# A change to a kernel

A Trainium2 kernel in raw Bass. Each change is traced through the code before it is run; then its result is given, and at the end why.

## The inputs

From the reference program:

~~~python
kernel_name = 'mk_xattn_ffn_d1_seqx_r8_f8f17d'
~~~

The reference program's inputs, by name, type and shape:

~~~text
x: float32 [2, 256, 256]
ctx_512: float32 [2, 512, 64]
L0_xattn_Wq: float32 [2048, 256]
L0_xattn_w_kc_q: float32 [16, 128, 192]
L0_xattn_w_kc_kv: float32 [16, 128, 64]
L0_xattn_W_qr: float32 [16, 192, 64]
L0_xattn_W_kr: float32 [16, 64, 64]
L0_xattn_Wo: float32 [256, 2048]
L0_ffn_gate_weight: float32 [32, 256]
L0_ffn_e_score_correction_bias: float32 [32]
L0_ffn_w1: float32 [32, 128, 256]
L0_ffn_w3: float32 [32, 128, 256]
L0_ffn_w2: float32 [32, 256, 128]
L0_ffn_ws1: float32 [128, 256]
L0_ffn_ws3: float32 [128, 256]
L0_ffn_ws2: float32 [256, 128]
~~~

## The kernel

This version passes the check below. Parts that the changes do not touch are left out, as marked.

~~~python
from contextlib import ExitStack
import numpy as np
import concourse.bass as bass
from concourse import mybir
ALU = mybir.AluOpType
ACT = mybir.ActivationFunctionType
AX = mybir.AxisListType
F32 = mybir.dt.float32
F32R = mybir.dt.float32r
U32 = mybir.dt.uint32
BF16 = mybir.dt.bfloat16
P = 128
B, S, D = 2, 256, 256
L, DC = 512, 64
H, K, R, CQ = 16, 128, 64, 192
T = B * S
TT = T // P
ND = D // P
LC = L // P
HALF = CQ // 2
E, G, GE, TOPG, TOPK, I = 32, 4, 8, 2, 4, 128
SCALE = 2.5
EPS = 1e-5
HG = 4
NG = H // HG
NPG = HG // 2
NP = H // 2
NQT = 3
TAIL = 2 * HALF - P
REST = HALF - TAIL
WM = HG * (D + CQ)
WG = NPG * NQT * P + NPG * P
WN = HG * (DC + D)
WGRP = WM + WG + WN
TILES = H * B * (S // P)
TPG = TILES // NG
WE = 2 * ND * I + D
# ... lines 38 to 41 left out
NG_U = NU - DIR
XG, XS, YS, GS = 4, 4, 4, 4
NK = TT * TOPK
C_LT, C_ONE, C_IOTA, C_PAD, C_VAL, C_TS, C_TI, C_END = 0, P, P + E, P + E + BLK, P + 2 * E + BLK, P + 2 * E + BLK + NK, \
    P + 3 * E + BLK + NK, P + 4 * E + BLK + NK
C_OV, C_END = C_END, C_END + E
C_ST, C_EX, C_DG, C_END = C_END, C_END + E, C_END + 2 * E, C_END + 3 * E
CODE_TAKEN, CODE_EXPERT, CODE_OWN = 1 << 20, 8192, 4096
LOWEST, KILLED, GONE = -3.0e38, -3.1e38, 3.0e38
SPL_M = 3
GRPS = TILES // 4
QR, PR = 3, 4
# ... lines 54 to 60 stand in the diff
        def sem(name):
            return stack.enter_context(nc.semaphore(name))
        x_sb = sb("x_sb", [P, TT, D])
        xn = sb("xn", [P, TT, D])
        xnT = sb("xnT", [P, 2, ND, T], F32R)
        nmat = sb("nmat", [P, NP, D])
        rope = sb("rope", [P, NQT, 2, S])
        rtmp = sb("rtmp", [P, 4, T])
        kdup = sb("kdup", [P, 2, B * L], F32R)
        prob = sb("prob", [P, 3, L])
        pT = sb("pT", [P, PR, LC, S])
        ctmp = sb("ctmp", [P, 2, S])
        ctT = sb("ctT", [P, NP, T])
        kv = sb("kv", [P, B * LC, DC])
        kvr = sb("kvr", [P, B * LC, 2, DC])
        kvtab = sb("kvtab", [P, LC, 2, DC])
        ident = sb("ident", [P, P])
        iota = sb("iota", [P, E])
        gateT = sb("gateT", [P, ND, E])
# ... lines 80 to 89 left out
        g8 = sb("g8", [P, TT, G, 8])
# ... lines 91 to 124 left out
        def sb_early(name, shape, dt=F32):
            return early.enter_context(nc.sbuf_tensor(name, shape, dt))
        wring = sb_early("wring", [P, 2 * WGRP])
        msplit = sb_early("msplit", [P, SPL_M * 2 * WE], F32R)
        abuf = sb_early("abuf", [P, 2, 2 * NQT, T])
        roped = sb_early("roped", [P, NPG, NQT, T])
        qsp = sb_early("qsp", [P, QR, 2, T], F32R)
        gmat = sb_early("gmat", [P, NPG, NQT, P])
# ... lines 133 to 139 stand in the diff
        r_ps = bank[3:5]
        n_ps = (bank[2], bank[5])
        gsum_ps = bank[2][:, 0:E]
        o_ps = bank[0:2]
        lgT_ps = bank[7][:, 0:P]
        g_ps = bank[6][:, 0:P]
        sh_ps = bank[0:2]
        sy_ps = (bank[2], bank[5])
        rank_ps = bank[6][:, 0:TT * E]
        base_ps = bank[3][:, 0:E]
        incl_ps = bank[3][0:E, E:2 * E]
        eo_ps = bank[4][0:E, 0:E]
        cnt_ps = bank[7][0:E, 0:E]
        inv_ps = bank[7][0:BLK, 0:2 * NU]
        xt_ps = bank[3]
        hu_ps = bank[0:2]
        gt_ps = bank[6]
        acc_ps = (bank[4], bank[7])
        sw_ps = bank[7][0:BLK, D:D + 2 * DIR]
        yu_ps = (bank[2], bank[5])
        def half_of(g):
            return (g % 2) * WGRP
        def wq(g, i, dc):
            a = half_of(g) + i * (D + CQ) + dc * P
            return wring[:, a:a + P]
        def wkcq(g, i):
            a = half_of(g) + i * (D + CQ) + D
            return wring[:, a:a + CQ]
        def wqrT(g, j, k):
            a = half_of(g) + WM + (j * NQT + k) * P
            return wring[:, a:a + P]
        def wkrT(g, j):
            a = half_of(g) + WM + NPG * NQT * P + j * P
            return wring[:, a:a + P]
        def wkv(g, i):
            a = half_of(g) + WM + WG + i * DC
            return wring[:, a:a + DC]
        def woT(g, i):
            a = half_of(g) + WM + WG + HG * DC + i * D
            return wring[:, a:a + D]
        m_v = msplit[:, 0:2 * ND * NPG * NQT * P].rearrange("p (s d j k n) -> p s d j k n", s=2, d=ND, j=NPG, k=NQT)
        moe = kvtab[:, :, :, :].rearrange("p n a c -> p (n a c)")
        rt_flat = rtmp[:, :, :].rearrange("p a t -> p (a t)")
        w_shared = rt_flat[:, 0:WE]
        xT_f = kvr[:, :, :, :].rearrange("p n a c -> p (n a c)").rearrange("p (d t) -> p d t", d=ND)
        xraw_T = pT[:, :, :, :].rearrange("p r c s -> p (r c s)")[:, 0:ND * T].rearrange("p (d t) -> p d t", d=ND)
# ... lines 186 to 189 left out
        ones = xnT[:, :, :, :].rearrange("p a d t -> p (a d t)")
# ... lines 191 to 195 left out
        xg = rope[:, :, :, :].rearrange("p k a s -> p (k a) s")
        xTu = nmat[:, 0:XS, :].rearrange("p r (d q) -> p r d q", d=ND)
        yu = nmat[:, XS:XS + YS, :]
# ... lines 199 to 202 left out
        one_hot = kdup[:, :, :].rearrange("p a t -> p (a t)").rearrange("p (r i t) -> p r i t", r=2, i=2)
        yd = xnT[:, :, :, :].rearrange("p a d t -> p (a d t)").rearrange("p (r i a d) -> p r i a d", r=2, i=2, a=2)
        tokens = rt_flat[:, 2 * T:3 * T]
        w_both = ct_flat[:, 6 * T:6 * T + 2 * NK * DIR].rearrange("p (s i e) -> p s i e", s=2, e=DIR)
        y4 = ctT[:, :, :].rearrange("p n t -> p (n t)").rearrange("p (t k d) -> p t k d", t=TT, k=TOPK)
        iota_both = moe[:, C_OV:C_EX].rearrange("p (s e) -> p s e", s=2)
        iota_ex, diag_e = moe[:, C_EX:C_DG], moe[0:E, C_DG:C_END]
# ... lines 210 to 215 stand in the diff
            return ap.bitcast(F32)
        d_x = sem("d_x"); d_kv = sem("d_kv"); d_const = sem("d_const"); d_rope = sem("d_rope"); d_gate = sem("d_gate")
        d_wm = [[sem(f"d_wm{i}_{j}") for j in range(HG)] for i in range(2)]
        d_wg = [sem(f"d_wg{i}") for i in range(2)]
# ... lines 220 to 230 left out
        kT_mm = sem("kT_mm"); kT_hi = sem("kT_hi"); kT_lo = sem("kT_lo")
        wk_full = sem("wk_full"); wk_out = sem("wk_out"); m_lo = sem("m_lo")
        rope_a = sem("rope_a"); rope_p = sem("rope_p")
# ... lines 234 to 248 left out
        xt_mm = sem("xt_mm"); xt_ev = sem("xt_ev"); hu_mm = sem("hu_mm"); su_done = sem("su_done"); gu_done = sem("gu_done")
        gt_mm = sem("gt_mm"); gt_ev = sem("gt_ev"); yu_mm = sem("yu_mm"); yu_ev = sem("yu_ev")
        fill_in = sem("fill_in"); q_own = sem("q_own"); q_swap = sem("q_swap")
        d_iota = sem("d_iota"); w_one = sem("w_one"); sw_mm = sem("sw_mm"); sw_done = sem("sw_done")
# ... lines 253 to 259 stand in the diff
        ]
        def steps(t):
# ... lines 262 to 274 stand in the diff
        Q_DONE = [[max(use(g, kind, j) for kind in "ABC") + 1 for j in range(NPG)] for g in range(NG)]
        def await_out(eng, t):
            n, r = divmod(t, 4)
            k = len([i for i in range(r + 1) if i in BY_V])
            if r + 1 > k or n:
                eng.wait_ge(t_out, (4 - len(BY_V)) * n + r + 1 - k)
# ... lines 281 to 287 stand in the diff
            rest = [m_v[:, s, :, j, 2, :].rearrange("p d (a i n) -> p d a i n", a=2, i=2)[:, :, :, hd, :] for s in range(2)]
            return [(own[0], own[1], src[:, :, :, 0:TAIL]), (rest[0], rest[1], src[:, :, :, TAIL:HALF])]
        block = stack.enter_context(nc.Block())
        def rope_tile(eng, link, g, j, k, scratch):
            if g >= 1:
                eng.wait_ge(wk_full, use(g - 1, "RP"[j], 2) + 1)
            own, other = abuf[:, j, k, :], abuf[:, j, NQT + k, :]
            cos = rope[:, k, 0, :].unsqueeze(1).to_broadcast([P, B, S])
            sin = rope[:, k, 1, :].unsqueeze(1).to_broadcast([P, B, S])
            t0, t1 = rtmp[:, scratch, :], rtmp[:, scratch + 1, :]
            eng.tensor_tensor(t0.rearrange("p (b s) -> p b s", b=B), own.rearrange("p (b s) -> p b s", b=B), cos, ALU.mult)
            link(eng.tensor_tensor(t1.rearrange("p (b s) -> p b s", b=B), other.rearrange("p (b s) -> p b s", b=B), sin,
                                   ALU.mult))
            return eng.tensor_tensor(roped[:, j, k, :], t0, t1, ALU.add)
        def await_roped(eng, p, k):
            if (p, k) in BY_DVE:
                eng.wait_ge(rope_a, BY_DVE.index((p, k)) + 1)
            else:
                eng.wait_ge(rope_p, BY_POOL.index((p, k)) + 1)
        def await_ropes(eng):
            eng.wait_ge(rope_p, len(BY_POOL))
            if BY_DVE:
                eng.wait_ge(rope_a, len(BY_DVE))
        @block.sync
        def _(sp):
            sp.dma_start(x_sb[:, :, :], x).then_inc(d_x, 16)
            def load_group(g, part):
                if part[0] == "m":
                    a, n, s = int(part[1]) * (D + CQ), D + CQ, d_wm[g % 2][int(part[1])]
                else:
                    a, n, s = {"g": (WM, WG, d_wg[g % 2]), "n": (WM + WG, WN, d_wn[g % 2])}[part]
                sp.dma_start(wring[:, half_of(g) + a:half_of(g) + a + n], w_attn[g, :, a:a + n]).then_inc(s, 16)
            load_group(0, "m0")
            sp.dma_start(ident[:, :], ident_in).then_inc(d_const, 16)
            for i in range(1, HG):
                load_group(0, f"m{i}")
# ... lines 324 to 329 stand in the diff
                load_group(1, part)
            sp.dma_start(gateT[:, :, :], w_gate).then_inc(d_gate, 16)
            sp.dma_start(bias[:, :], gate_bias).then_inc(d_gate, 16)
            sp.dma_start(iota[:, :], iota_in).then_inc(d_gate, 16)
            sp.wait_ge(kv_roped, 1)
            sp.dma_start(moe[:, 0:C_END], moe_c).then_inc(d_moe, 16)
            for g in range(2, NG):
                sp.wait_ge(wk_full, N_DONE[g - 2])
                for part in ("m0", "m1", "m2", "m3", "g", "n"):
                    load_group(g, part)
            def load_expert(e):
                sp.dma_start(wall[:, e * WE:(e + 1) * WE], w_exp[e]).then_inc(d_ws, 16)
            held = 0
            for n, end in enumerate((WGRP, 2 * WGRP, 2 * WGRP + SPL_M * 2 * WE, 2 * WGRP + SPL_M * 2 * WE + 4 * NQT * T)):
                if n == 0:
                    sp.wait_ge(wk_full, N_DONE[NG - 2])
                elif n == 1:
                    sp.wait_ge(wk_full, N_DONE[NG - 1])
                elif n == 2:
                    sp.wait_ge(wk_full, max(*Q_DONE[NG - 1], N_DONE[NG - 1]))
                else:
                    await_ropes(sp)
# ... lines 352 to 354 left out
            sp.wait_ge(q_lo, NP)
            sp.dma_start(w_shared, w_sh).then_inc(d_sh, 16)
            while (held + 1) * WE <= 2 * WGRP + SPL_M * 2 * WE + 4 * NQT * T + NPG * NQT * T:
                load_expert(held)
                held += 1
            sp.wait_ge(s_mm, TILES)
            sp.dma_start(tokens, iota_t).then_inc(d_iota, 16)
# ... lines 362 to 364 left out
            for tt in range(TT):
                sp.wait_ge(x2_n, tt + 1)
                sp.dma_start(xn_dram[tt * P:(tt + 1) * P, :], xn[:, tt, :]).then_inc(d_xn[tt], 16)
            for j in range(NG_U // 2):
                sp.wait_ge(yu_ev, j + 1)
                r = 2 * j % YS
                sp.dma_start(y_dram[2 * j * P:(2 * j + 2) * P, :].rearrange("(r p) d -> p r d", r=2), yu[:, r:r + 2, :]) \
                  .then_inc(d_yu[j % (YS // 2)], 16)
            for tt in range(TT):
                sp.wait_ge(fin, tt + 1)
                sp.dma_start(out[tt * P:(tt + 1) * P, :], x_sb[:, tt, :]).then_inc(d_out, 16)
            sp.wait_ge(d_out, 16 * TT)
        @block.tensor
        def _(pe):
            def split3(out_ap, a_hi, a_lo, b_hi, b_lo, first, last):
                pe.matmul(out_ap, a_hi, b_hi, start=first, stop=False)
                pe.matmul(out_ap, a_hi, b_lo, start=False, stop=False)
                return pe.matmul(out_ap, a_lo, b_hi, start=False, stop=last)
            def fill(n):
                for _ in range(n):
# ... lines 385 to 410 stand in the diff
                if kind in "MGABCN":
                    u = use(g, kind, i)
                    bank_free(u)
# ... lines 414 to 431 stand in the diff
                    k = "ABC".index(kind)
                    if u == use(0, "A", 0):
                        first_turned(u)
# ... lines 435 to 441 stand in the diff
                    j = "RP".index(kind)
# ... lines 443 to 455 stand in the diff
                elif kind == "X":
                    pe.wait_ge(d_const, 16)
                    for tt in range(TT):
                        pe.wait_ge(ln_xn, tt + 1)
                        for dc in range(ND):
                            mm = pe.transpose(t_ps[dc][:, tt * P:(tt + 1) * P], xn[:, tt, dc * P:(dc + 1) * P], ident[:, :])
                    mm.then_inc(xT_mm, 1)
# ... lines 463 to 473 stand in the diff
                        mm = pe.matmul(o_ps[tt // 2][:, (tt % 2) * D:(tt % 2 + 1) * D], ctT[:, i, tt * P:(tt + 1) * P],
                                       nmat[:, i, :], start=(i == 0 and tt % 2 == 0), stop=(i == NP - 1 and tt % 2 == 1),
                                       skip_group_check=True)
                        if i == NP - 1 and tt % 2 == 1:
                            mm.then_inc(o_mm, 1)
                elif kind == "S":
                    for tt in range(TT):
                        pe.matmul(o_ps[tt // 2][:, (tt % 2) * D:(tt % 2 + 1) * D], ident[:, :], x_sb[:, tt, :],
                                  start=False, stop=False, skip_group_check=True)
            def scores(t):
                n, hh, st = t // 4, (t // 2) % 2, t % 2
                p, b = divmod(n, 2)
# ... lines 486 to 491 stand in the diff
                pe.matmul(s_ps[t % 3][:, :], q, kdup[:, 0, b * L:(b + 1) * L], start=True, stop=False)
                pe.matmul(s_ps[t % 3][:, :], q, kdup[:, 1, b * L:(b + 1) * L], start=False, stop=True) \
                  .then_inc(s_mm, 1)
            def transposes(t):
# ... lines 496 to 498 left out
                for lc in range(LC):
                    mm = pe.transpose(t_ps[t % 2][:, lc * P:(lc + 1) * P], probs[t % 4][:, lc * P:(lc + 1) * P],
                                      ident[:, :])
                mm.then_inc(t_mm, 1)
            def quotients(n):
                pe.wait_ge(s_wide, n + 1)
                for st in range(2):
                    mm = pe.transpose(pv_ps[:, S + st * P:S + (st + 1) * P], wide[:, n % 2, st, :], ident[:, :])
                mm.then_inc(r_mm, 1)
            def attend(n):
# ... lines 509 to 512 left out
                for lc in range(LC):
                    for hh in range(2):
                        mm = pe.matmul(pv_ps[hh * DC:(hh + 1) * DC, 0:S], kvr[:, b * LC + lc, 0, :],
                                       pT[:, (2 * n + hh) % PR, lc, :], start=(lc == 0), stop=(lc == LC - 1))
                        if lc == LC - 1:
                            mm.then_inc(pv_mm, 1)
            pe.wait_ge(fill_in, 1)
            for s in PROLOGUE:
# ... lines 521 to 646 left out
            pe.transpose(g_ps, lgT, ident[:, :]).then_inc(lg_mm, 1)
# ... lines 648 to 694 left out
            for j in range(NU // 2 + 3):
# ... lines 696 to 709 left out
                elif j - 3 >= NG_U // 2:
                    combine(j - 3 - NG_U // 2)
                if 2 <= j < NU // 2 + 1:
                    out_rows(j - 2)
        @block.scalar
        def _(act):
# ... lines 716 to 721 stand in the diff
                if kind == "M":
                    if g >= 1:
                        act.wait_ge(wk_full, Q_DONE[g - 1][i // 2])
                    parts = m_parts(u, i)
                    for dst, _, src in parts[:-1]:
                        act.copy(dst, src)
                    act.copy(parts[-1][0], parts[-1][2]).then_inc(wk_out, 1)
# ... lines 729 to 751 stand in the diff
                    act.wait_ge(xT_mm, 1)
                    for dc in range(ND):
                        act.copy(xnT[:, 0, dc, :], t_ps[dc][:, :]).then_inc(xT_hi, 1)
# ... lines 755 to 761 stand in the diff
                    act.wait_ge(t_mm, t - 3)
                act.activation(probs[t % 4], s_ps[t % 3][:, :], ACT.Exp, bias=nmax[:, t:t + 1],
                               accum_out=psum_e[:, t:t + 1]).then_inc(s_exp, 1)
            def prob_out(t):
                hb = t // 2
                act.wait_ge(t_mm, t + 1)
                if hb >= PR:
                    act.wait_ge(pv_mm, 2 * ((hb - PR) // 2) + 2)
                act.copy(pT[:, hb % PR, :, (t % 2) * P:(t % 2 + 1) * P],
                         t_ps[t % 2][:, :].rearrange("p (c q) -> p c q", c=LC)).then_inc(t_out, 1)
            def quotient_rows(n):
# ... lines 773 to 775 left out
                act.copy(ctmp[:, n % 2, :], pv_ps[:, S:2 * S]).then_inc(c_half, 1)
            for s in PROLOGUE:
# ... lines 778 to 796 left out
            for k in range(TT // 2):
                act.wait_ge(o_mm, k + 1)
                act.copy(x_sb[:, 2 * k:2 * k + 2, :].rearrange("p t d -> p (t d)"), o_ps[k][:, :]).then_inc(x1_done, 1)
            for k in range(TT // 2):
                act.wait_ge(y_mm, k + 1)
                act.copy(xraw_T[:, :, k * 2 * P:(k + 1) * 2 * P], r_ps[k][:, :].rearrange("p (d q) -> p d q", d=ND)).then_inc(y_fa, 1)
# ... lines 803 to 813 left out
            for k in range(TT // 2):
                act.wait_ge(n_mm, k + 1)
                act.copy(xT_f[:, :, k * 2 * P:(k + 1) * 2 * P], n_ps[k][:, :].rearrange("p (d q) -> p d q", d=ND)).then_inc(n_ev, 1)
# ... lines 817 to 824 left out
            def x_evict(j):
# ... lines 826 to 829 left out
                act.copy(xTu[:, r:r + 2, :, :].rearrange("p r d q -> p (r d q)"), xt_ps[:, :]).then_inc(xt_ev, 1)
            def gT_evict(j):
# ... lines 832 to 835 left out
                act.copy(gTu[:, r:r + 2, :].rearrange("p r n -> p (r n)"), gt_ps[:, 0:2 * P]).then_inc(gt_ev, 1)
# ... lines 837 to 862 left out
        def _(dve):
            links = [0]
            def link(ins):
                links[0] += 1
                ins.then_inc(chain_v, 1)
                dve.wait_ge(chain_v, links[0])
            def norm_rows(o, got, signal):
                dve.wait_ge(got, 1)
                link(dve.reciprocal(rstd[:, o:o + TT, 0], std[:, o:o + TT, 0]))
                for tt in range(TT):
                    dve.tensor_scalar(xn[:, tt, :], x_sb[:, tt, :], mv[:, o + tt, 0:1], rstd[:, o + tt, :],
                                      ALU.subtract, ALU.mult).then_inc(signal, 1)
# ... lines 875 to 880 left out
            dve.wait_ge(d_x, 16)
            for tt in range(TT):
                last = dve.bn_stats(stat[:, tt, :], x_sb[:, tt, :])
            link(last)
# ... lines 885 to 916 stand in the diff
                        dve.wait_ge(xT_hi, dc + 1)
                        dve.tensor_tensor(xnT[:, 1, dc, :], t_ps[dc][:, :], f(xnT[:, 0, dc, :]), ALU.subtract) \
                           .then_inc(xT_lo, 1)
# ... lines 920 to 926 stand in the diff
                dve.tensor_reduce(nmax[:, t:t + 1], s_ps[t % 3][:, :], AX.X, ALU.max, negate=True).then_inc(s_max, 1)
            def inverse(n):
                dve.wait_ge(s_exp, 4 * n + 4)
                dve.reciprocal(rsum[:, 4 * n:4 * n + 4], psum_e[:, 4 * n:4 * n + 4]).then_inc(s_inv, 1)
# ... lines 931 to 933 left out
                dve.tensor_copy(wide[:, n % 2, :, :].rearrange("p s (h d) -> p s h d", h=2),
                                rsum[:, 4 * n:4 * n + 4].rearrange("p (h s) -> p s h", h=2).unsqueeze(3).to_broadcast([P, 2, 2, DC])) \
                   .then_inc(s_wide, 1)
            def prob_out(t):
                hb = t // 2
                dve.wait_ge(t_mm, t + 1)
                if hb >= PR:
                    dve.wait_ge(pv_mm, 2 * ((hb - PR) // 2) + 2)
                dve.tensor_copy(pT[:, hb % PR, :, (t % 2) * P:(t % 2 + 1) * P],
                                t_ps[t % 2][:, :].rearrange("p (c q) -> p c q", c=LC)).then_inc(t_outv, 1)
            def ctx(n):
# ... lines 945 to 947 left out
                dve.tensor_tensor(ctT[:, p, b * S:(b + 1) * S], pv_ps[:, 0:S], ctmp[:, n % 2, :], ALU.mult).then_inc(c_sum, 1)
            for s in PROLOGUE:
# ... lines 950 to 971 left out
            dve.scalar_tensor_tensor(gateT[:, :, :], gsum_ps.unsqueeze(1).to_broadcast([P, ND, E]), -1.0 / D, gateT[:, :, :],
                                     ALU.mult, ALU.add).then_inc(gate_c, 1)
# ... lines 974 to 983 left out
            dve.scalar_tensor_tensor(shift[:, :, 0], mv[:, TT:2 * TT, 0], -1.0, rstd[:, TT:2 * TT, 0], ALU.mult, ALU.mult).then_inc(rs_done, 1)
# ... lines 985 to 987 left out
            dve.tensor_tensor(sfc[:, :, :], g_ps.rearrange("p (t e) -> p t e", t=TT), rstd[:, TT:2 * TT, :].to_broadcast([P, TT, E]),
                              ALU.mult).then_inc(lg_n, 1)
# ... lines 990 to 1030 left out
            def slots():
# ... lines 1032 to 1034 left out
                dve.tensor_scalar(over[0:E, 2, :], over[0:E, 1, :], -8388608.0, 0.0, ALU.add, ALU.max).then_inc(ov_done, 1)
# ... lines 1036 to 1040 left out
                dve.tensor_tensor(found[0:E, :], iota[0:E, :], incl_ps, ALU.is_ge).then_inc(cmp_done, 1)
# ... lines 1042 to 1047 left out
                dve.tensor_scalar(eo[0:E, :], eo_ps, float(E - 1), float(WE), ALU.min, ALU.mult).then_inc(eo_done, 1)
# ... lines 1049 to 1051 left out
                for tt in range(TT):
                    ks = slice(tt * TOPK, (tt + 1) * TOPK)
                    dve.tensor_tensor(hot_both[:, :, ks, :], iota_both.unsqueeze(2).to_broadcast([P, 2, TOPK, E]),
                                      key[:, :, ks].unsqueeze(3).to_broadcast([P, 2, TOPK, E]), ALU.is_equal).then_inc(hot_done, 1)
                link(dve.tensor_scalar(pickr[:, :], picki[:, :], BLK - 1, None, ALU.bitwise_and))
                for tt in range(TT):
                    ks = slice(tt * TOPK, (tt + 1) * TOPK)
                    dve.tensor_tensor(one_r[:, ks, :], iota_b.unsqueeze(1).to_broadcast([P, TOPK, BLK]),
                                      pickr[:, ks].unsqueeze(2).to_broadcast([P, TOPK, BLK]), ALU.is_equal).then_inc(r_done, 1)
# ... lines 1061 to 1073 left out
            def weight_ones():
                tw = topw[:, 1, :, :].rearrange("p t k -> p (t k)")
                dve.tensor_tensor(w_both, hot_both[:, :, :, NG_U:NU],
                                  tw.unsqueeze(1).unsqueeze(3).to_broadcast([P, 2, NK, DIR]), ALU.mult).then_inc(w_one, 1)
# ... lines 1078 to 1090 left out
            def weighted_rows(p):
# ... lines 1092 to 1096 left out
                for i in range(2):
                    last = dve.scalar_tensor_tensor(yd[:, p % 2, i, 1, :], yu_ps[j % 2][:, i * D:(i + 1) * D], wslot[:, 2 * p + i:2 * p + i + 1],
# ... lines 1099 to 1106 left out
            def tables():
# ... lines 1108 to 1110 left out
                for n in range(2):
                    dve.scalar_tensor_tensor(idx[n * BLK:(n + 1) * BLK, :], inv_ps[:, n * NU:(n + 1) * NU], -1.0,
                                             empty[:, n * NU:(n + 1) * NU], ALU.add, ALU.add).then_inc(idx_done, 1)
            def gated(j):
# ... lines 1115 to 1117 left out
                dve.tensor_tensor(gu[:, :, :], hu_ps[j % 2][:, :].rearrange("p (r n) -> p r n", r=2)[:, :, I:2 * I], su[:, :, :],
                                  ALU.mult).then_inc(gu_done, 1)
# ... lines 1120 to 1132 left out
            dve.tensor_tensor(sh_g, sh_ps[1][:, :], sh_s, ALU.mult).then_inc(sh_gated, 1)
# ... lines 1134 to 1156 left out
            def add_sum(tt):
                dve.wait_ge(acc_end, tt // 2 + 1)
                return dve.tensor_tensor(x_sb[:, tt, :], acc_ps[tt // 2][:, (tt % 2) * D:(tt % 2 + 1) * D], x_sb[:, tt, :], ALU.add)
# ... lines 1160 to 1166 left out
            dve.scalar_tensor_tensor(x_sb[:, TT - 1, :], y4[:, TT - 1, TOPK - 1, :], topw[:, 0, TT - 1, TOPK - 1:TOPK], x_sb[:, TT - 1, :],
                                     ALU.mult, ALU.add).then_inc(fin, 1)
        @block.gpsimd
        def _(pool):
            links = [0]
            def link(ins):
                links[0] += 1
                ins.then_inc(chain_p, 1)
                pool.wait_ge(chain_p, links[0])
            pool.wait_ge(d_kv, 32)
            hd = DC // 2
            for b in range(B):
                rows = slice(b * LC, (b + 1) * LC)
                pool.tensor_tensor(kvr[:, rows, 0, :], kv[:, rows, :], kvtab[:, :, 0, :], ALU.mult)
                pool.tensor_tensor(kvr[:, rows, 1, 0:hd], kv[:, rows, hd:DC], kvtab[:, :, 1, 0:hd], ALU.mult)
                link(pool.tensor_tensor(kvr[:, rows, 1, hd:DC], kv[:, rows, 0:hd], kvtab[:, :, 1, hd:DC], ALU.mult))
            link(pool.tensor_tensor(kvr[:, :, 0, :], kvr[:, :, 0, :], kvr[:, :, 1, :], ALU.add))
            pool.tensor_copy(kvr[:, :, 1, :], kvr[:, :, 0, :]).then_inc(kv_roped, 1)
            def ropes(g, j):
                p = NPG * g + j
# ... lines 1187 to 1197 stand in the diff
            pool.wait_ge(d_moe, 16)
            pool.tensor_copy(lower_b[:, :], lower).then_inc(const_b, 1)
            def gather(u):
                if u >= XG:
                    pool.wait_ge(xt_mm, (u - XG) // 2 + 1)
                pool.indirect_dma_start(xg[:, u % XG, :], None, xn_dram, bass.IndirectOffsetOnAxis(idx[:, u:u + 1], 0)) \
                    .then_inc(d_xg[u % XG], 16)
            def collect(tt, k):
                i = tt * TOPK + k
                pool.indirect_dma_start(y4[:, tt, k, :], None, y_dram, bass.IndirectOffsetOnAxis(place[:, i:i + 1], 0)) \
# ... lines 1208 to 1230 left out
    return np.repeat(np.sin(f), 2, axis=-1), np.repeat(np.cos(f), 2, axis=-1)
# ... lines 1232 to 1235 left out
def kernel(x, ctx_512, L0_xattn_Wq, L0_xattn_w_kc_q, L0_xattn_w_kc_kv, L0_xattn_W_qr, L0_xattn_W_kr, L0_xattn_Wo,
# ... lines 1237 to 1245 left out
    w_attn = np.zeros((NG, P, WGRP), f32)
    wq = a(L0_xattn_Wq).reshape(NG, HG, K, D)
    wkcq = a(L0_xattn_w_kc_q).reshape(NG, HG, K, CQ)
    w_attn[:, :, 0:WM] = np.concatenate([wq, wkcq], axis=3).transpose(0, 2, 1, 3).reshape(NG, K, WM)
    wqr, wkr = a(L0_xattn_W_qr), a(L0_xattn_W_kr)
    rows = tile_rows()
    for g in range(NG):
        for j in range(NPG):
            for k in range(NQT):
                for i in range(2):
                    own = np.nonzero(rows[k][:, 0] == i)[0]
                    w_attn[g, i * R:(i + 1) * R, WM + (j * NQT + k) * P + own] = \
                        wqr[g * HG + 2 * j + i, rows[k][own, 1], :]
        for j in range(NPG):
            for i in range(2):
                col = WM + NPG * NQT * P + j * P + i * DC
                w_attn[g, i * R:(i + 1) * R, col:col + DC] = wkr[g * HG + 2 * j + i].T
    o = WM + WG
    w_attn[:, :, o:o + HG * DC] = a(L0_xattn_w_kc_kv).reshape(NG, HG, K, DC).transpose(0, 2, 1, 3).reshape(NG, K, HG * DC)
    w_attn[:, :, o + HG * DC:] = a(L0_xattn_Wo).T.reshape(NG, HG, K, D).transpose(0, 2, 1, 3).reshape(NG, K, HG * D)
    gate_l = c(a(L0_ffn_gate_weight).T.reshape(ND, P, E).transpose(1, 0, 2))
    bias_l = c(np.broadcast_to(a(L0_ffn_e_score_correction_bias), (P, E)))
    def expert(w1, w3, w2):
        up = np.stack([w.transpose(0, 2, 1).reshape(-1, ND, P, I) for w in (w1, w3)], 3)
        return np.concatenate([up.transpose(0, 2, 1, 3, 4).reshape(-1, P, 2 * ND * I), w2.transpose(0, 2, 1)], axis=2)
    w_exp = expert(a(L0_ffn_w1), a(L0_ffn_w3), a(L0_ffn_w2))
    w_sh = expert(a(L0_ffn_ws1)[None], a(L0_ffn_ws3)[None], a(L0_ffn_ws2)[None])[0]
    sin_q, cos_q = rope_tables(S, CQ)
    rope_q = np.zeros((P, NQT, 2, S), f32)
    for k in range(NQT):
# ... lines 1276 to 1281 stand in the diff
    ident = np.eye(P, dtype=f32)
    iota = c(np.broadcast_to(np.arange(E, dtype=f32), (P, E)))
    moe_c = np.zeros((P, C_END), f32)
    moe_c[:, C_LT:C_ONE] = np.triu(np.ones((P, P), f32), 1) + CODE_TAKEN * np.eye(P, dtype=f32)
    moe_c[:, C_ONE:C_IOTA] = 1.0
    moe_c[:, C_IOTA:C_PAD] = np.arange(BLK)
    row = np.arange(P)[:, None]
    moe_c[:, C_PAD:C_VAL] = 1 + (np.arange(NU) * P + row) % T
    tk = np.arange(NK)
    moe_c[:, C_VAL:C_TS] = (tk // TOPK) * P + row + 1
    moe_c[0:E, C_TS:C_TI] = np.triu(np.ones((E, E), f32), 1)
    moe_c[0:E, C_TI:C_OV] = np.triu(np.ones((E, E), f32))
    moe_c[:, C_OV:C_ST] = BLK * (1 + np.arange(E))
    moe_c[:, C_ST:C_EX] = CODE_TAKEN + CODE_OWN + CODE_EXPERT * np.arange(E)
    moe_c[:, C_EX:C_DG] = CODE_EXPERT * np.arange(E)
# ... lines 1297 to 1303 stand in the diff
    xn_dram = nc.dram_tensor("xn_rows", (T, D), F32, kind="Internal").ap()
    y_dram = nc.dram_tensor("y_rows", (NG_U * P, D), F32, kind="Internal").ap()
    out = nc.dram_tensor("out_rows", (T, D), F32, kind="ExternalOutput").ap()
    build(nc, *aps, xn_dram, y_dram, out)
    r = run_bass_kernel_spmd(nc, [{f"in_{n}": v for n, v in arrays.items()}], core_ids=[0])
    return r.results[0]["out_rows"].reshape(B, S, D)
~~~

## The check

Each version is built for the chip and then run in the instruction-level simulator with its race detector on. The run must end, and the outputs must be finite and agree with the reference within bounds. A version can fail by a data race, a semaphore race, a deadlock, NaN or inf, wrong values, a read of memory that it has not written, or a refusal by the build. The simulator fills memory that was never written with NaN and refuses most reads of bytes that still belong to an earlier tile. The race detector takes semaphore waits and drains, with what follows from them, as order. Queue order serves between TensorE's matmuls and transposes, except in the row-tile case below; on another engine it does not order a compute instruction's write after an earlier compute instruction's read, whatever the distance. It also counts as data races, when nothing orders them, two engines on one PSUM bank and 32-partition quadrant, reads included; two matmuls from different row tiles of one tiling mode into one bank and quadrant; and two Pool instructions in which different Q7 cores both read or both write the same 16 partitions, the cores being counted from each operand's start partition. A wait on an engine's compute instruction covers its earlier compute instructions. Most reads of SBUF or PSUM bytes last written under another tensor's name are refused, padding included.

## Change 1, to the kernel above

~~~diff
--- before.py
+++ after.py
@@ -54,7 +54,7 @@
 LOOK, ALAG, CLAG = 2, 5, 7
 PACE = 3
 BY_V = (1, 3)
-def build(nc, x, ctx_kv, w_attn, w_gate, gate_bias, w_exp, rope_q, rope_kv, ident_in, iota_in, w_sh, moe_c, iota_t, xn_dram, y_dram, out):
+def build(nc, x, ctx_kv, w_attn, w_gate, gate_bias, w_exp, rope_q, rope_x, rope_kv, ident_in, iota_in, w_sh, moe_c, iota_t, xn_dram, y_dram, out):
     with ExitStack() as stack:
         def sb(name, shape, dt=F32):
             return stack.enter_context(nc.sbuf_tensor(name, shape, dt))
@@ -133,7 +133,7 @@
         early.close()
         wall = sb("wall", [P, E * WE])
         bank = [stack.enter_context(nc.psum_tensor(f"bank{i}", [P, 512], F32)) for i in range(8)]
-        work = bank[0:2]
+        shared = bank[0:2]
         s_ps = bank[2:5]
         t_ps = bank[5:7]
         pv_ps = bank[7]
@@ -210,6 +210,7 @@
         lower, ones_e, iota_b = moe[:, C_LT:C_ONE], moe[:, C_ONE:C_IOTA], moe[:, C_IOTA:C_PAD]
         pad_row, val_row = moe[:, C_PAD:C_VAL], moe[:, C_VAL:C_TS]
         tri_s, tri_i = moe[0:E, C_TS:C_TI], moe[0:E, C_TI:C_OV]
+        rope_turn = pT[:, PR - 1, 0:2, :]
         probs = [prob[:, 0, :], prob[:, 1, :], prob[:, 2, :], xn[:, 0:2, :].rearrange("p t d -> p (t d)")]
         wide = xn[:, 2:4, :].rearrange("p t (s m) -> p t s m", s=2)
         def f(ap):
@@ -253,7 +254,7 @@
         acc_end = sem("acc_end"); oh_done = sem("oh_done"); yd_hi = sem("yd_hi"); acc_mm = sem("acc_mm")
         fin = sem("fin")
         PLAN = [
-            {2: "M0", 3: "M1", 4: "-P0 -P1 -P2 A0", 5: "-N0 -N1", 6: "B0", 7: "C0 G0", 8: "M2 M3", 9: "A1 G1", 10: "B1 R0 R1 R2", 11: "C1", 13: "N0", 15: "P0 P1 P2"},
+            {0: "-B1 -C1", 1: "-z1 -G1", 2: "M0", 3: "M1", 4: "-P0 -P1 -P2 A0", 5: "-N1", 6: "B0", 7: "C0 G0", 8: "M2 M3", 9: "A1 G1", 10: "B1 R0 R1 R2", 11: "C1", 13: "N0", 15: "P0 P1 P2"},
             {0: "-N1", 3: "M0 M1", 6: "A0 B0 M2", 7: "G0 M3 C0", 9: "z0 A1 B1", 10: "R0 R1 R2", 11: "C1", 12: "G1", 14: "P0 P1", 15: "P2 N0"},
             {1: "-N1", 2: "M0", 3: "M1", 6: "A0 B0", 7: "M2 C0", 8: "G0 M3", 10: "A1 B1", 11: "R0 R1 R2 C1", 13: "N0", 14: "G1", 15: "N1"},
             {0: "-P0 -P1 -P2", 2: "O0 O1 O2 O3", 8: "O4", 11: "S0", 15: "O5 O6"},
@@ -262,13 +263,21 @@
             g = t // TPG
             for s in PLAN[g].get(t % TPG, "").split():
                 yield (g, s[1], int(s[2])) if s[0] == "-" else (g + 1, s[0], int(s[1]))
-        PROLOGUE = [(0, s[0], int(s[1])) for s in "W6 M0 M1 W1 X0 E0 W3 A0 B0 x0 G0 C0 M2 W5 z0 M3 R0 K0 R1 R2 A1 B1 C1 G1".split()]
+        PROLOGUE = [(0, s[0], int(s[1])) for s in "W6 M0 M1 W1 X0 M2 E0 W1 A0 x0 B0 C0 z0 M3 G0 K0 R0 N0 R1 R2 A1".split()]
         SEQ = PROLOGUE + [s for t in range(TILES) for s in steps(t)]
         USED = [s for s in SEQ if s[1] in "MGABCN" or (s[1] in "RP" and s[2] == NQT - 1)]
         USE = {s: u for u, s in enumerate(USED)}
         BY_DVE = [(NPG * g + i, "xyz".index(kind)) for g, kind, i in SEQ if kind in "xyz"]
         BY_POOL = [(p, k) for p in range(NP) for k in range(NQT) if (p, k) not in BY_DVE]
-        TURNED = [s for s in USED if s[1] in "ABC"]
+        AHEAD = ((0, "A", 0), (0, "C", 0), (0, "C", 1))
+        TURNED = [s for s in USED if s[1] in "ABC" and s not in AHEAD]
+        OWN_BANK = {(0, "M", 2): 2, (0, "M", 3): 3, (0, "C", 0): 4}
+        SHARED = [s for s in USED if s not in OWN_BANK]
+        def work(u):
+            s = USED[u]
+            return bank[OWN_BANK[s]] if s in OWN_BANK else shared[SHARED.index(s) % 2]
+        def out_count(u):
+            return len([s for s in USED[:u + 1] if s not in AHEAD])
         def use(g, kind, i):
             return USE[g, kind, i]
         N_DONE = [max(use(g, kind, i) for kind, i in (("N", 1), ("M", HG - 1), ("G", 1))) + 1 for g in range(NG)]
@@ -281,7 +290,7 @@
             if k or (n and BY_V):
                 eng.wait_ge(t_outv, len(BY_V) * n + k)
         def m_parts(u, i):
-            src = work[u % 2][:, 0:ND * CQ].rearrange("p (d a n) -> p d a n", d=ND, a=2)
+            src = work(u)[:, 0:ND * CQ].rearrange("p (d a n) -> p d a n", d=ND, a=2)
             j = i // 2
             hd = i % 2
             own = [m_v[:, s, :, j, hd, :].rearrange("p d (a n) -> p d a n", a=2) for s in range(2)]
@@ -324,6 +333,7 @@
             sp.dma_start(kv[:, :, :], ctx_kv).then_inc(d_kv, 16)
             sp.dma_start(kvtab[:, :, :, :], rope_kv).then_inc(d_kv, 16)
             sp.dma_start(rope[:, :, :, :], rope_q).then_inc(d_rope, 16)
+            sp.dma_start(rope_turn, rope_x).then_inc(d_rope, 16)
             load_group(0, "g")
             load_group(0, "n")
             for part in ("m0", "m1", "m2", "m3", "g", "n"):
@@ -385,26 +395,29 @@
                     pe.matmul(pv_ps[:, 0:S], prob[:, 0, 0:P], prob[:, 0, 0:S], start=True, stop=True)
             def first_turned(u):
                 m_hi, m_low = m_v[:, 0, :, 0, 0, :], m_v[:, 1, :, 0, 0, :]
-                pe.wait_ge(wk_out, use(0, "M", 1) + 1)
+                pe.wait_ge(wk_out, out_count(use(0, "M", 1)))
                 for dc in range(ND):
                     pe.wait_ge(xT_hi, dc + 1)
-                    pe.matmul(work[u % 2][:, :], m_hi[:, dc, :], xnT[:, 0, dc, :], start=(dc == 0), stop=False)
+                    pe.matmul(work(u)[:, :], m_hi[:, dc, :], xnT[:, 0, dc, :], start=(dc == 0), stop=False)
                 pe.wait_ge(m_lo, 2)
                 for dc in range(ND):
-                    pe.matmul(work[u % 2][:, :], m_low[:, dc, :], xnT[:, 0, dc, :], start=False, stop=False)
+                    pe.matmul(work(u)[:, :], m_low[:, dc, :], xnT[:, 0, dc, :], start=False, stop=False)
                 for dc in range(ND):
                     pe.wait_ge(xT_lo, dc + 1)
-                    mm = pe.matmul(work[u % 2][:, :], m_hi[:, dc, :], xnT[:, 1, dc, :], start=False, stop=(dc == ND - 1))
+                    mm = pe.matmul(work(u)[:, :], m_hi[:, dc, :], xnT[:, 1, dc, :], start=False, stop=(dc == ND - 1))
                 mm.then_inc(wk_full, 1)
             def bank_free(u):
-                if u >= 2:
-                    g, kind, i = USED[u - 2]
+                n = SHARED.index(USED[u]) if USED[u] in SHARED else 0
+                if n >= 2:
+                    g, kind, i = SHARED[n - 2]
                     if kind == "M":
                         pe.wait_ge(m_lo, HG * g + i + 1)
                     elif kind in "RP":
                         pe.wait_ge(q_lo, NPG * g + "RP".index(kind) + 1)
+                    elif (g, kind, i) in AHEAD:
+                        await_roped(pe, NPG * g + i, "ABC".index(kind))
                     else:
-                        pe.wait_ge(wk_out, u - 1)
+                        pe.wait_ge(wk_out, out_count(use(g, kind, i)))
                         if kind in "ABC":
                             pe.wait_ge(q_swap, TURNED.index((g, kind, i)) + 1)
             def step(g, kind, i):
@@ -414,18 +427,18 @@
                 if kind == "M":
                     pe.wait_ge(d_wm[g % 2][i], 16 * (g // 2 + 1))
                     for dc in range(ND):
-                        mm = pe.matmul(work[u % 2][:, dc * CQ:(dc + 1) * CQ], wq(g, i, dc), wkcq(g, i),
+                        mm = pe.matmul(work(u)[:, dc * CQ:(dc + 1) * CQ], wq(g, i, dc), wkcq(g, i),
                                        start=True, stop=True)
                     mm.then_inc(wk_full, 1)
                 elif kind == "G":
                     pe.wait_ge(d_wg[g % 2], 16 * (g // 2 + 1))
                     for k in range(NQT):
-                        mm = pe.matmul(work[u % 2][:, k * P:(k + 1) * P], wqrT(g, i, k), wkrT(g, i), start=True, stop=True)
+                        mm = pe.matmul(work(u)[:, k * P:(k + 1) * P], wqrT(g, i, k), wkrT(g, i), start=True, stop=True)
                     mm.then_inc(wk_full, 1)
                 elif kind == "N":
                     pe.wait_ge(d_wn[g % 2], 16 * (g // 2 + 1))
                     for k in range(2):
-                        mm = pe.matmul(work[u % 2][k * DC:(k + 1) * DC, 0:D], wkv(g, 2 * i + k), woT(g, 2 * i + k),
+                        mm = pe.matmul(work(u)[k * DC:(k + 1) * DC, 0:D], wkv(g, 2 * i + k), woT(g, 2 * i + k),
                                        start=True, stop=True)
                     mm.then_inc(wk_full, 1)
                 elif kind in "ABC":
@@ -435,7 +448,7 @@
                         return
                     pe.wait_ge(m_lo, HG * g + 2 * i + 2)
                     for dc in range(ND):
-                        mm = split3(work[u % 2][:, :], m_v[:, 0, dc, i, k, :], m_v[:, 1, dc, i, k, :],
+                        mm = split3(work(u)[:, :], m_v[:, 0, dc, i, k, :], m_v[:, 1, dc, i, k, :],
                                     xnT[:, 0, dc, :], xnT[:, 1, dc, :], dc == 0, dc == ND - 1)
                     mm.then_inc(wk_full, 1)
                 elif kind in "RP":
@@ -443,13 +456,13 @@
                     u = use(g, kind, 2)
                     if i == 0:
                         bank_free(u)
-                        pe.wait_ge(wk_out, use(g, "G", j) + 1)
+                        pe.wait_ge(wk_out, out_count(use(g, "G", j)))
                     await_roped(pe, NPG * g + j, i)
                     if i < 2:
-                        pe.matmul(work[u % 2][i * R:(i + 1) * R, :], gmat[:, j, i, i * R:(i + 1) * R], roped[:, j, i, :],
+                        pe.matmul(work(u)[i * R:(i + 1) * R, :], gmat[:, j, i, i * R:(i + 1) * R], roped[:, j, i, :],
                                   start=True, stop=False, skip_group_check=True)
                     else:
-                        pe.matmul(work[u % 2][:, :], gmat[:, j, i, :], roped[:, j, i, :],
+                        pe.matmul(work(u)[:, :], gmat[:, j, i, :], roped[:, j, i, :],
                                   start=False, stop=True, skip_group_check=True).then_inc(wk_full, 1)
                 elif kind == "W":
                     fill(i)
@@ -463,11 +476,11 @@
                 elif kind == "K":
                     pe.wait_ge(kv_roped, 1)
                     for n in range(B * LC):
-                        mm = pe.transpose(s_ps[n // LC][:, (n % LC) * P:(n % LC + 1) * P],
+                        mm = pe.transpose(t_ps[n // LC][:, (n % LC) * P:(n % LC + 1) * P],
                                           kvr[:, n, :, :].rearrange("p a c -> p (a c)"), ident[:, :])
                     mm.then_inc(kT_mm, 1)
                 elif kind == "O":
-                    pe.wait_ge(wk_out, len(USED))
+                    pe.wait_ge(wk_out, out_count(len(USED) - 1))
                     pe.wait_ge(q_lo, NP)
                     pe.wait_ge(c_sum, 2 * i + 2)
                     for tt in range(TT):
@@ -486,6 +499,7 @@
                 pe.wait_ge(q_lo, p + 1)
                 if t == 0:
                     pe.wait_ge(kT_lo, 2)
+                    pe.wait_ge(m_lo, HG)
                 if t >= 3:
                     pe.wait_ge(s_exp, t - 2)
                 q = qsp[:, p % QR, hh, b * S + st * P:b * S + (st + 1) * P]
@@ -716,6 +730,8 @@
             act.wait_ge(ln_mv, TT)
             act.activation(std[:, 0:TT, 0], mv[:, 0:TT, 1], ACT.Sqrt, bias=epsc[:, :]).then_inc(ln_std, 1)
             def step(g, kind, i):
+                if (g, kind, i) in AHEAD:
+                    return
                 if kind in "MGABCN":
                     u = use(g, kind, i)
                     act.wait_ge(wk_full, u + 1)
@@ -729,23 +745,23 @@
                 elif kind == "G":
                     if g >= 1:
                         act.wait_ge(wk_full, use(g - 1, "RP"[i], 2) + 1)
-                    act.copy(gmat[:, i, :, :].rearrange("p k n -> p (k n)"), work[u % 2][:, 0:NQT * P]).then_inc(wk_out, 1)
+                    act.copy(gmat[:, i, :, :].rearrange("p k n -> p (k n)"), work(u)[:, 0:NQT * P]).then_inc(wk_out, 1)
                 elif kind == "N":
-                    act.copy(nmat[:, NPG * g + i, :], work[u % 2][:, 0:D]).then_inc(wk_out, 1)
+                    act.copy(nmat[:, NPG * g + i, :], work(u)[:, 0:D]).then_inc(wk_out, 1)
                 elif kind in "ABC":
                     k = "ABC".index(kind)
                     if g >= 1:
                         await_roped(act, NPG * (g - 1) + i, k)
-                    act.copy(abuf[:, i, k, :], work[u % 2][:, :]).then_inc(q_own, 1)
-                    act.copy(abuf[0:TAIL, i, NQT + k, :], work[u % 2][TAIL:P, :]).then_inc(wk_out, 1)
+                    act.copy(abuf[:, i, k, :], work(u)[:, :]).then_inc(q_own, 1)
+                    act.copy(abuf[0:TAIL, i, NQT + k, :], work(u)[TAIL:P, :]).then_inc(wk_out, 1)
                 elif kind in "RP" and i == NQT - 1:
                     p = NPG * g + "RP".index(kind)
                     u = use(g, kind, i)
                     act.wait_ge(wk_full, u + 1)
                     if p >= QR:
                         act.wait_ge(s_mm, 8 * (p - QR + 1))
-                    act.copy(qsp[0:R, p % QR, 0, :], work[u % 2][0:R, :])
-                    act.copy(qsp[R:P, p % QR, 1, :], work[u % 2][R:P, :]).then_inc(wk_out, 1)
+                    act.copy(qsp[0:R, p % QR, 0, :], work(u)[0:R, :])
+                    act.copy(qsp[R:P, p % QR, 1, :], work(u)[R:P, :]).then_inc(wk_out, 1)
                 elif kind == "E":
                     act.activation(warm[:, 0:1], epsc[:, :], ACT.Exp)
                 elif kind == "X":
@@ -755,7 +771,7 @@
                 elif kind == "K":
                     act.wait_ge(kT_mm, 1)
                     for n in range(2):
-                        act.copy(kdup[:, 0, n * L:(n + 1) * L], s_ps[n][:, :]).then_inc(kT_hi, 1)
+                        act.copy(kdup[:, 0, n * L:(n + 1) * L], t_ps[n][:, :]).then_inc(kT_hi, 1)
             def exps(t):
                 act.wait_ge(s_max, t + 1)
                 if t >= 4:
@@ -885,32 +901,48 @@
             for tt in range(TT):
                 dve.bn_aggr(mv[:, tt, :], stat[:, tt, :]).then_inc(ln_mv, 1)
             norm_rows(0, ln_std, ln_xn)
+            def rope_banked(u, j, k):
+                rows = work(u)[:, :].rearrange("p (b s) -> p b s", b=B)
+                cos = rope[:, k, 0, :].unsqueeze(1).to_broadcast([P, B, S])
+                sin = rope_turn[:, k // 2, :].unsqueeze(1).to_broadcast([P, B, S])
+                t0, t1 = (rtmp[:, n, :].rearrange("p (b s) -> p b s", b=B) for n in range(2))
+                for a, b in ((slice(0, TAIL), slice(TAIL, P)), (slice(TAIL, P), slice(0, TAIL))):
+                    dve.tensor_tensor(t1[a], rows[b], sin[b], ALU.mult)
+                link(dve.tensor_tensor(t0, rows, cos, ALU.mult))
+                return dve.tensor_tensor(roped[:, j, k, :], rtmp[:, 0, :], rtmp[:, 1, :], ALU.add)
             def step(g, kind, i):
                 if kind == "M":
                     u = use(g, kind, i)
-                    dve.wait_ge(wk_out, u + 1)
+                    dve.wait_ge(wk_out, out_count(u))
                     for n, (hi, lo, src) in enumerate(m_parts(u, i)):
                         last = dve.tensor_tensor(lo, src, f(hi), ALU.subtract)
                     last.then_inc(m_lo, 1)
-                elif kind in "ABC":
+                elif kind in "ABC" and (g, kind, i) not in AHEAD:
                     k, n = "ABC".index(kind), TURNED.index((g, kind, i))
                     dve.wait_ge(q_own, n + 1)
                     if g >= 1:
                         await_roped(dve, NPG * (g - 1) + i, k)
-                    dve.tensor_copy(abuf[TAIL:P, i, NQT + k, :], work[use(g, kind, i) % 2][0:TAIL, :]).then_inc(q_swap, 1)
+                    dve.tensor_copy(abuf[TAIL:P, i, NQT + k, :], work(use(g, kind, i))[0:TAIL, :]).then_inc(q_swap, 1)
+                elif kind in "xyz" and (g, "ABC"["xyz".index(kind)], i) in AHEAD:
+                    k = "xyz".index(kind)
+                    u = use(g, "ABC"[k], i)
+                    dve.wait_ge(d_rope, 32)
+                    dve.wait_ge(wk_full, u + 1)
+                    rope_banked(u, i, k).then_inc(rope_a, 1)
+                    await_roped(dve, NPG * g + i, k)
                 elif kind in "xyz":
                     k = "xyz".index(kind)
-                    dve.wait_ge(d_rope, 16)
-                    dve.wait_ge(wk_out, use(g, "ABC"[k], i) + 1)
+                    dve.wait_ge(d_rope, 32)
+                    dve.wait_ge(wk_out, out_count(use(g, "ABC"[k], i)))
                     dve.wait_ge(q_swap, TURNED.index((g, "ABC"[k], i)) + 1)
                     rope_tile(dve, link, g, i, k, 0).then_inc(rope_a, 1)
                     await_roped(dve, NPG * g + i, k)
                 elif kind in "RP" and i == NQT - 1:
                     p = NPG * g + "RP".index(kind)
                     u = use(g, kind, i)
-                    dve.wait_ge(wk_out, u + 1)
-                    dve.tensor_tensor(qsp[R:P, p % QR, 0, :], work[u % 2][0:R, :], f(qsp[0:R, p % QR, 0, :]), ALU.subtract)
-                    dve.tensor_tensor(qsp[0:R, p % QR, 1, :], work[u % 2][R:P, :], f(qsp[R:P, p % QR, 1, :]), ALU.subtract) \
+                    dve.wait_ge(wk_out, out_count(u))
+                    dve.tensor_tensor(qsp[R:P, p % QR, 0, :], work(u)[0:R, :], f(qsp[0:R, p % QR, 0, :]), ALU.subtract)
+                    dve.tensor_tensor(qsp[0:R, p % QR, 1, :], work(u)[R:P, :], f(qsp[R:P, p % QR, 1, :]), ALU.subtract) \
                        .then_inc(q_lo, 1)
                 elif kind == "X":
                     for dc in range(ND):
@@ -920,7 +952,7 @@
                 elif kind == "K":
                     for n in range(2):
                         dve.wait_ge(kT_hi, n + 1)
-                        dve.tensor_tensor(kdup[:, 1, n * L:(n + 1) * L], s_ps[n][:, :], f(kdup[:, 0, n * L:(n + 1) * L]),
+                        dve.tensor_tensor(kdup[:, 1, n * L:(n + 1) * L], t_ps[n][:, :], f(kdup[:, 0, n * L:(n + 1) * L]),
                                           ALU.subtract).then_inc(kT_lo, 1)
             def row_max(t):
                 dve.wait_ge(s_mm, t + 1)
@@ -1187,11 +1219,11 @@
                 for k in range(NQT):
                     if (p, k) in BY_DVE:
                         continue
-                    pool.wait_ge(wk_out, use(g, "ABC"[k], j) + 1)
+                    pool.wait_ge(wk_out, out_count(use(g, "ABC"[k], j)))
                     pool.wait_ge(q_swap, TURNED.index((g, "ABC"[k], j)) + 1)
                     rope_tile(pool, link, g, j, k, 2).then_inc(rope_p, 1)
                     await_roped(pool, p, k)
-            pool.wait_ge(d_rope, 16)
+            pool.wait_ge(d_rope, 32)
             for g in range(NG):
                 for j in range(NPG):
                     ropes(g, j)
@@ -1276,6 +1308,7 @@
         col = rows[k][:, 1]
         rope_q[:, k, 0] = cos_q.T[col]
         rope_q[:, k, 1] = sin_q.T[col] * np.where(col < HALF, f32(-1), f32(1))[:, None]
+    rope_x = c(np.stack([np.roll(rope_q[:, k, 1], TAIL, axis=0) for k in (0, 2)], 1))
     sin_k, cos_k = rope_tables(L, DC)
     sign = np.where(np.arange(DC) < DC // 2, f32(-1), f32(1))
     rope_kv = c(np.stack([cos_k, sin_k * sign], 1).reshape(LC, P, 2, DC).transpose(1, 0, 2, 3).astype(f32))
@@ -1297,7 +1330,7 @@
     moe_c[0:E, C_DG:C_END] = np.diag(CODE_EXPERT // BLK * np.arange(E))
     nc = bacc.Bacc("TRN2", target_bir_lowering=False, num_devices=1)
     arrays = {"x": x_l, "ctx_kv": kv_l, "w_attn": w_attn, "w_gate": gate_l, "gate_bias": bias_l, "w_exp": c(w_exp),
-              "rope_q": rope_q, "rope_kv": rope_kv, "ident": ident, "iota": iota, "w_sh": c(w_sh), "moe_c": moe_c,
+              "rope_q": rope_q, "rope_x": rope_x, "rope_kv": rope_kv, "ident": ident, "iota": iota, "w_sh": c(w_sh), "moe_c": moe_c,
               "iota_t": c(np.broadcast_to(np.arange(T, dtype=f32), (P, T)))}
     aps = [nc.dram_tensor(f"in_{n}", v.shape, mybir.dt.from_np(v.dtype), kind="ExternalInput").ap()
            for n, v in arrays.items()]
~~~

### Trace

1. The diff, hunk by hunk.
 - `build` signature, `arrays`, host `rope_x`: a new input [P, 2, S].
 - `work` list becomes `shared` (banks 0 and 1); `work(u)` is now a function.
 - `rope_turn`: a view of `pT` slot 3, chunks 0 to 1.
 - PLAN[0] and PROLOGUE: new order. B1, C1, z1 and G1 move to t = 0 and 1; N0 moves into the prologue.
 - `AHEAD`, `TURNED`, `OWN_BANK` (M2 to bank 2, M3 to bank 3, C0 to bank 4), `SHARED`, `out_count`.
 - SP: one more DMA on `d_rope`.
 - PE: `bank_free` over `SHARED`; K writes `t_ps` (banks 5, 6); `scores(0)` also waits `m_lo`.
 - ACT: returns for `AHEAD`; K reads `t_ps`.
 - DVE: `rope_banked`; `d_rope` 32. Pool: `out_count`, `d_rope` 32.

2. Semaphore counts. USED begins M0 M1 M2 A0 B0 C0 M3 G0 N0 R A1 B1 C1 G1, then group 1. R is listed at R2, after N0, and `wk_full` is raised by R2, also after N0. PE therefore raises `wk_full` in USED order. ACT raises `wk_out` once per item that is not in `AHEAD`, in the same order. `out_count`: M0 1, M1 2, M2 3, B0 4, M3 5, G0 6, N0 7, R 8, A1 9, B1 10, G1 11. A0, C0 and C1 never raise it. Every printed `wk_out` wait uses `out_count`. TURNED is B0, A1, B1, ...; `q_own` and `q_swap` are raised by the same filter, so their indices agree.

3. DVE and Pool division. `xyz` items in SEQ are x0, z0, z1 and group 2's z0, so `BY_DVE` is (0,0), (0,2), (1,2), (4,2). The first three match `AHEAD` exactly. Pool takes (0,1), (1,0), (1,1), ... and calls `TURNED.index` only on B0, A1, B1, ..., all present. The DVE step for a C in `AHEAD` matches no branch and does nothing; that is intended.

4. Shared banks. SHARED: 0 M0, 1 M1, 2 A0, 3 B0, 4 G0, 5 N0, 6 R, 7 A1, 8 B1, 9 C1, 10 G1, 11 M0 of group 1, 12 M1, 13 P, 14 A0, 15 N1. Waits two back:
 - A0 on M0: `m_lo` 1. B0 on M1: `m_lo` 2.
 - G0 on A0: `await_roped(pe, 0, 0)`, so `rope_a` 1, raised after DVE's last read of bank 0.
 - N0 on B0: `wk_out` 4 and `q_swap` 1. R on G0: `wk_out` 6. A1 on N0: `wk_out` 7. B1 on R: `q_lo` 1.
 - C1 on A1: `wk_out` 9, `q_swap` 2. G1 on B1: `wk_out` 10, `q_swap` 3.
 - Group 1 M0 on C1: `rope_a` 3. P on M0: `m_lo` 5. N1 on P: `q_lo` 2.
 Each covers the last reader. Does N0 between R0 and R1 harm the R accumulation? R is in bank 0 and N0 in bank 1; the Trainium skill's PSUM page limits the clearing by a first matmul to one bank, so it does not.

5. Own banks against scores. M2 and M3 are read by ACT (before `wk_out`), then by DVE, which raises `m_lo`. `scores(0)` now has `pe.wait_ge(m_lo, HG)`, that is 4, before any write of bank 2, and PE carries it to bank 3. C0 in bank 4 is read by DVE in z0; `scores(0)` waits `q_lo` 1, raised in DVE's R2 step after z0. Banks 2 to 4 have no earlier printed user; `fill` writes `pv_ps`, bank 7. These places are ordered.

6. K in `t_ps`. X filled banks 5 and 6, read by ACT (`xT_hi`) and DVE (`xT_lo`). K itself waits only `kv_roped`. Can it overwrite X too early? PE passes `first_turned` at A0 earlier, with `pe.wait_ge(xT_lo, dc + 1)` up to 2, and `xT_hi` 2. Both readers are finished. Afterwards `scores(0)` waits `kT_lo` 2, and DVE itself waited `kT_hi` 2, so the probability transposes come after both K reads, provided `scores(0)` precedes them on PE; their softmax input requires it.

7. `rope_banked` values. TAIL = 2*96 - 128 = 64. First pass: output rows 0:64, inputs 64:128 of the bank and of `rope_turn`. `np.roll` by 64 puts the original sine of row i at row 64 + i, so t1[i] = work[64+i] * sin[i], just what `other * sin` gave. The second pass is the mirror. `k // 2` maps 0 to 0 and 2 to 1, matching the stack over (0, 2). The host dictionary places `rope_x` between `rope_q` and `rope_kv`, as `build` expects.

8. `rope_banked` legality and order. Each multiply has one PSUM and one SBUF tensor, within the PSUM page's limit of one PSUM input for VectorE. The bank and sine slices start at the same partition. Outputs start 64 away, as in the swap `tensor_copy`. The final add has two SBUF inputs both from partition 0, so the quadrant hang does not arise. `link` on the t0 multiply waits for its completion, which covers both t1 writes, and only then does the add read them. Reuse of `rtmp` 0 and 1 by the next rope follows `await_roped(dve, ...)`; Pool uses 2 and 3. `abuf` tiles that are never filled in group 0 (A0, C0, C1) are not read, because `rope_tile` is not called for them.

9. `rope_turn` lifetime. The DMA raises `d_rope`, two transfers share it, and all printed waits ask for 32, the full total, so no partial count can pass. The last read is z1 at t = 1. Slot 3 is first overwritten by `prob_out(6)`, since 6 // 2 = 3. Is that ordered after the read? It waits `t_mm` 7, which needs the exponent and score of tile 6. PE reaches group 1's M0 at t = 2 and there waits `rope_a` 3. The loop lines that place `scores(6)` are left out, but with `LOOK` = 2 it comes after t = 2; `row_max(6)` on DVE likewise comes after z1 and is waited on through `s_max`. All bytes stay under the name `pT`.

10. Deadlock walk. DVE: M0 M1 X0 M2 x0 B0 z0 M3 K0 R2 A1. x0 needs `wk_full` 4 from PE's A0, which needs `xT_lo` 2 and `m_lo` 2, both earlier on DVE. z0 needs `wk_full` 6; C0 needs only `m_lo` 2. G0 on PE needs x0. R1 needs Pool's B0 rope, which needs `wk_out` 4 and `q_swap` 1, given before. A1 needs `m_lo` 4, after z0 on DVE and without dependence on A1. ACT's N0 follows its K0, which needs only PE's K, already earlier. z1 at t = 1 needs C1 issued at t = 0; G1 at t = 1 precedes P0 at t = 4. No cycle appears.

11. Reuse of group 0 data. `Q_DONE` and `N_DONE` are maxima over `wk_full` indices and still cover C1, G1 and N1 after the reorder. In group 1, `await_roped` for `abuf` over-waits on DVE ropes that happened at t = 1 or before. O waits `out_count(len(USED) - 1)`, the real final count.

12. Weighing. No fault is found. The riskiest access is the direct DVE read of a shared bank by z1, closed by `await_roped(pe, NPG * g + i, "ABC".index(kind))` before group 1's M0; next is K over X's banks, closed by A0's `xT_lo` wait. What remains is the loop interleaving that is left out. The forecast is a pass.

Verdict before the run: it passes the check (chance of passing: 87 in 100).

### Result

The version passed the check.

## Why change 1 passed

A near version deadlocked:

~~~text
DeadlockException: Deadlock detected!
simulate(): machine quiescent with 30 timeline(s) still parked — deadlock:
  core 0 I-247: parked on SemWait { wait: SyncWait { sync_type: semaphore, id: 160, ant_name: Some("wk_out"), wait_mode: sem_ge_imm, wait_value: Some(7), wait_reg: None }, receive_overhead_ns: 12 }
  core 0 I-2873: parked on SemWait { wait: SyncWait { sync_type: semaphore, id: 159, ant_name: Some("wk_full"), wait_mode: sem_ge_imm, wait_value: Some(9), wait_reg: None }, receive_overhead_ns: 8 }
[cut]
~~~

From that version to this one:

~~~diff
--- before.py
+++ after.py
@@ -255,5 +255,5 @@
         fin = sem("fin")
         PLAN = [
-            {0: "-C1", 1: "-G1", 2: "M0", 3: "M1", 4: "A0", 5: "-P0 -P1 -P2", 6: "B0", 7: "C0 G0", 8: "M2 M3", 9: "A1 G1", 10: "B1 R0 R1 R2", 11: "C1", 13: "N0", 15: "P0 P1 P2"},
+            {0: "-B1 -C1", 1: "-z1 -G1", 2: "M0", 3: "M1", 4: "-P0 -P1 -P2 A0", 5: "-N1", 6: "B0", 7: "C0 G0", 8: "M2 M3", 9: "A1 G1", 10: "B1 R0 R1 R2", 11: "C1", 13: "N0", 15: "P0 P1 P2"},
             {0: "-N1", 3: "M0 M1", 6: "A0 B0 M2", 7: "G0 M3 C0", 9: "z0 A1 B1", 10: "R0 R1 R2", 11: "C1", 12: "G1", 14: "P0 P1", 15: "P2 N0"},
             {1: "-N1", 2: "M0", 3: "M1", 6: "A0 B0", 7: "M2 C0", 8: "G0 M3", 10: "A1 B1", 11: "R0 R1 R2 C1", 13: "N0", 14: "G1", 15: "N1"},
@@ -264,5 +264,5 @@
             for s in PLAN[g].get(t % TPG, "").split():
                 yield (g, s[1], int(s[2])) if s[0] == "-" else (g + 1, s[0], int(s[1]))
-        PROLOGUE = [(0, s[0], int(s[1])) for s in "W6 M0 M1 W1 X0 M2 E0 W1 A0 x0 B0 C0 z0 M3 G0 K0 R0 N0 N1 R1 R2 A1 B1".split()]
+        PROLOGUE = [(0, s[0], int(s[1])) for s in "W6 M0 M1 W1 X0 M2 E0 W1 A0 x0 B0 C0 z0 M3 G0 K0 R0 N0 R1 R2 A1".split()]
         SEQ = PROLOGUE + [s for t in range(TILES) for s in steps(t)]
         USED = [s for s in SEQ if s[1] in "MGABCN" or (s[1] in "RP" and s[2] == NQT - 1)]
@@ -270,5 +270,5 @@
         BY_DVE = [(NPG * g + i, "xyz".index(kind)) for g, kind, i in SEQ if kind in "xyz"]
         BY_POOL = [(p, k) for p in range(NP) for k in range(NQT) if (p, k) not in BY_DVE]
-        AHEAD = ((0, "A", 0), (0, "C", 0))
+        AHEAD = ((0, "A", 0), (0, "C", 0), (0, "C", 1))
         TURNED = [s for s in USED if s[1] in "ABC" and s not in AHEAD]
         OWN_BANK = {(0, "M", 2): 2, (0, "M", 3): 3, (0, "C", 0): 4}
~~~

The weak place is R's bank wait. `bank_free(u)` runs at R0 (`if i == 0:`), but R joins `USED` only at R2, so everything between them is listed before R.

Here that is N0 alone. `SHARED` gives G0 4, N0 5, R 6, so R shares bank 0 with G0. `g, kind, i = SHARED[n - 2]` makes R0 wait for G0, `wk_out` 6. PE has already issued G0, so ACT can evict it. N0 uses bank 1.

The near version had `R0 N0 N1 R1 R2`. R became index 7, in N0's bank, and R0 waited for N0's eviction. Counting M0, M1, M2, B0, M3, G0, N0 gives `wk_out` 7, the value at I-247. PE could not issue N0 until R0's wait passed. ACT waited for N0's matmul: N0 is `USED` index 8, so `wk_full` 9, as at I-2873. The message names no engines; likely they are PE and ACT.

The deciding rule comes from the code: a bank wait must name an item that PE issues earlier. Dropping N1 from the prologue meets it.

On a chip. No chip run of this version is shown, and a pass in the simulator leaves that open.

The trace in hindsight. The forecast was right. Step 4 decided it: "R on G0: `wk_out` 6", with N0 in the other bank. It asked about N0 between R0 and R1 only for harm to the accumulation, and step 10's walk left out R0's wait, the one on which the near version hung.

Step 1 is false in "B1, C1, z1 and G1 move": z1 stands in neither the old `PLAN` nor the old `PROLOGUE`; it is added.

Step 9 rested on left-out loop lines for the place of `scores(6)`; step 6 took the order of the first probability transposes from their softmax input, and the lines where `transposes` would wait for it are left out too. The pass settles both doubts for this simulator run, as it does step 10's claim of no cycle.

To carry over. When a prologue is reordered around a multi-part step that takes its bank at its first part but is numbered at its last, recompute the item two places back and check that the same engine issues it before that first part.
